# A change to a kernel

A Trainium2 kernel in raw Bass. Each change is traced through the code before it is run; then its result is given, and at the end why.

## The inputs

From the reference program:

~~~python
kernel_name = 'mk_conv_preact_d2_conv_nchw256_f6e5a5'
~~~

The reference program's inputs, by name, type and shape:

~~~text
x: float32 [1, 256, 96, 96]
L0_conv_Wq: float32 [256, 256]
L0_conv_bq: float32 [256]
L0_conv_Wk: float32 [256, 256]
L0_conv_bk: float32 [256]
L0_conv_Wv: float32 [256, 256]
L0_conv_bv: float32 [256]
L1_conv_Wc: float32 [256, 256]
L1_conv_bc: float32 [256]
L1_conv_Woff: float32 [4, 2, 256]
L1_conv_boff: float32 [4, 2]
L1_conv_Wwt: float32 [4, 256]
L1_conv_bwt: float32 [4]
~~~

## The kernel

This version passes the check below. Parts that the changes do not touch are left out, as marked.

~~~python
import itertools
from contextlib import ExitStack
import numpy as np
import concourse.bass as bass
from concourse import mybir
F32 = mybir.dt.float32
BF16 = mybir.dt.bfloat16
F32R = mybir.dt.float32r
U32 = mybir.dt.uint32
ALU = mybir.AluOpType
ACT = mybir.ActivationFunctionType
AX_X = mybir.AxisListType.X
ds = bass.ds
P = 128
C, H, W = 256, 96, 96
HW = H * W
CB = C // P
NT = HW // P
# ... lines 19 to 21 left out
HEADS = 4
NFLOW = 3 * HEADS
NPROJ = C + NFLOW
LEVELS = 255.0
ROUND = 1.5 * 2.0 ** 23
CHUNK = 512
NCH = HW // CHUNK
# ... lines 29 to 96 left out
def build(nc, x, WqT, bq, WvT, bv, WpT, bp, out):
# ... lines 98 to 100 left out
    out_c = out.rearrange("a (t p) h w -> p (a t) (h w)", p=P)
    table = nc.dram_tensor("table", (HW + W, 2 * C), F32, kind="Internal").ap()
    with ExitStack() as ctx:
        def sb(name, shape, dt=F32):
            return ctx.enter_context(nc.sbuf_tensor(name, shape, dt))
        def sem(name):
            return ctx.enter_context(nc.semaphore(name))
        ps = ctx.enter_context(nc.psum_tensor("ps", [P, 8, CHUNK], F32))
        xs = sb("xs", [P, CB, HW])
        ident = sb("ident", [P, P])
# ... lines 111 to 138 left out
        with ExitStack() as c0:
# ... lines 140 to 149 left out
            early = sb0("early", [P, 4 * C])
# ... lines 151 to 160 left out
            with ExitStack() as c1:
# ... lines 162 to 213 left out
                with nc.Block(no_gpsimd_drain=True) as block:
                    @block.sync
                    def _(sp):
                        for t in range(CB):
                            first = 0
                            for i, n in enumerate(PIECES[t]):
                                here = slice(first * CHUNK, (first + n) * CHUNK)
                                sp.dma_start(xs[:, t, here], x_c[t][:, here]).then_inc(x_landed[t][i], 16)
                                first += n
                            if t == 0:
                                sp.dma_start(group[:, :], k_["group"]).then_inc(c_landed, 16)
                                sp.dma_start(wv[:, :, :], WvT.rearrange("(t p) n -> p t n", p=P)).then_inc(w_landed, 16)
                                sp.dma_start(column("bvp"), bv).then_inc(w_landed, 16)
                        sp.dma_start(ana[:, :, :], k_["ana"].bitcast(BF16)).then_inc(ana_landed, 16)
                        sp.dma_start(identb[:, :], k_["identb"].bitcast(BF16)).then_inc(bq_landed, 16)
                        sp.dma_start(wq[:, :, :], WqT.rearrange("(t p) n -> p t n", p=P)).then_inc(bq_landed, 16)
                        sp.dma_start(wp[:, :, :], WpT.rearrange("(t p) n -> p t n", p=P)).then_inc(bq_landed, 16)
                        sp.dma_start(pick, k_["pick"].bitcast(BF16)).then_inc(bq_landed, 16)
                        for r in range(3):
                            sp.dma_start(bq3[r:r + 1, :], bq.rearrange("(a n) -> a n", a=1)).then_inc(bq_landed, 16)
                        sp.dma_start(column("eye3")[0:3, :], k_["ident"][0:3, 0:3]).then_inc(bq_landed, 16)
                        sp.dma_start(ident[:, :], k_["ident"]).then_inc(bq_landed, 16)
                        sp.dma_start(sel, k_["sel"]).then_inc(sel_landed, 16)
                        sp.wait_ge(bq_landed, 16 * 9)
                        sp.wait_ge(ana_landed, 16)
                    @block.vector
                    def _(dve):
# ... lines 241 to 246 left out
                        def chunk_stats(t):
                            j = 0
                            for i, n in enumerate(PIECES[t]):
                                dve.wait_ge(x_landed[t][i], 16)
                                for _ in range(n):
                                    V.bn_stats(stats[:, t, j, :], xs[:, t, j * CHUNK:(j + 1) * CHUNK]).then_inc(stats_done, 1)
# ... lines 253 to 373 left out
                    def _(act):
                        S = nc.scalar
# ... lines 376 to 414 left out
                        def two_steps(t, pair):
                            nxt = (t, pair + 1) if pair + 1 < half else (t + 1, 0)
                            for u in range(2):
                                act.wait_ge(abs_free, t * NQ + 2 * pair + u + CB * NQ + 1)
# ... lines 419 to 428 left out
                    def _(pe):
                        T = nc.tensor
# ... lines 431 to 479 left out
                        def v_quarter(n, chunk, i):
                            if i == 0:
                                pe.wait_ge(v_free, n + 2)
                            h, kb = i // 2, i % 2
# ... lines 484 to 514 left out
            with ExitStack() as c3:
                SLOTS = 3
                stage_all = sb0("stage", [P, SLOTS, 4 * C])
# ... lines 518 to 526 left out
                LAG = 4
# ... lines 528 to 546 left out
                parts_ready = sem("parts_ready")
# ... lines 548 to 566 left out
                stored = [sem(f"stored{i}") for i in range(SLOTS)]
# ... lines 568 to 570 left out
                LATE_V = EARLY_V + STEP_V
# ... lines 572 to 575 left out
                def sb3(name, shape, dt=F32):
                    return c3.enter_context(nc.sbuf_tensor(name, shape, dt))
                QUAD = 4 * C
                FLOWS = slice(C, C + 2 * HEADS)
                HEADS_COLS = slice(C, NPROJ)
                PAIRS = NT // 2
                BY_HEAD = ((3, 3, 2, 2), (3, 2, 2, 2), (3, 3, 3, 3), (3, 3, 3, 2))
                def kind(t):
                    return t % 2 + (2 if t >= NT - 2 else 0)
                ON_DVE = [[(k, q) for k in range(HEADS) for q in range(n[k])] for n in BY_HEAD]
                ON_PE = [[(k, q) for k in range(HEADS) for q in range(4) if (k, q) not in mine] for mine in ON_DVE]
                ND = [len(mine) for mine in ON_DVE]
                NP = [len(mine) for mine in ON_PE]
                HALF = 5
                TURNS = []
                for t in range(NT + 1):
                    rest = [(t - 1, n) for n in range(HALF, ND[kind(t - 1)])] if t > 0 else []
                    first = [(t, n) for n in range(HALF)] if t < NT else []
                    both = itertools.zip_longest(rest, first)
                    TURNS.append([a for two in both for a in two if a is not None])
                PLACE = {a: i for i, a in enumerate(itertools.chain(*TURNS))}
                SIZES = [1, 3, 8] + [12] * 5
                MOST = max(SIZES)
                FIRST = [sum(SIZES[:g]) for g in range(len(SIZES))]
                assert sum(SIZES) == NT
                GROUP_OF = [g for g, n in enumerate(SIZES) for _ in range(n)]
                UP_FRONT = 3
                FLOWS_AHEAD = 20
                weights = sb3("weights", [P, NT, HEADS, 4])
                wsum = sb3("wsum", [P, NT])
                index = sb3("index", [P, NT, HEADS], U32)
                wps = sb3("wps", [P, CB, NPROJ])
                mg_wide = sb3("mg_wide", [P, CB, P])
                first_x = late_first[:, :].rearrange("p (c n) -> p c n", c=CB)
                bias = sb3("bias", [P, C])
                pos = sb3("pos", [P, MOST, NFLOW])
                low = sb3("low", [P, MOST, 2 * HEADS])
                base = sb3("base", [P, MOST, 2 * HEADS])
                off = sb3("off", [P, MOST, 2 * HEADS])
                row = sb3("row", [P, MOST, HEADS])
                tent = sb3("tent", [P, 2, MOST, 2 * HEADS])
                top = sb3("top", [P, MOST])
                expo = sb3("expo", [P, MOST, HEADS])
                total = sb3("total", [P, MOST])
                share = sb3("share", [P, MOST])
# ... lines 621 to 650 stand in the diff
                sample = [pick_mask[:, 0:CB * 2 * P].rearrange("p (c n) -> p c n", c=CB), sb3("sample1", [P, CB, 2 * P])[:, :, :]]
                grid_landed = sem("grid_landed")
                mean1_in = sem("mean1_in")
                mean1_out = sem("mean1_out")
                var1_in = sem("var1_in")
# ... lines 656 to 664 left out
                flow_psum = sem("flow_psum")
                flow_taken = sem("flow_taken")
                off_ready = sem("off_ready")
                index_ready = sem("index_ready")
                dist_ready = sem("dist_ready")
                tent_ready = sem("tent_ready")
# ... lines 671 to 688 stand in the diff
                def flow_bank(g):
                    return (1, 4, 5)[g] if g < UP_FRONT else 7
                def added_by(t, n):
                    return PLACE[t, n] + 1
                def last_of_head(t, k):
# ... lines 694 to 699 stand in the diff
                        sp.wait_ge(parts_ready, 2)
                        sp.dma_start(bias_row[:, :], bp.rearrange("(a n) -> a n", a=1).broadcast_to([P, NPROJ])).then_inc(grid_landed, 16)
                        sp.dma_start(grid[:, :, :], k_["grid"]).then_inc(grid_landed, 16)
                        sp.wait_ge(zeros_ready, 1)
                        sp.dma_start(table[0:W, 0:C], zeros).then_inc(edges_stored, 16)
                        sp.dma_start(table[HW:HW + W, C:2 * C], zeros).then_inc(edges_stored, 16)
                        def store(n):
                            u = n % SLOTS
                            for h in range(2):
                                sp.wait_ge(stage_ready, 2 * n + h + 1)
                                r = chunk_of(n) * CHUNK + h * 2 * P
                                sp.dma_start(table[r + W:r + W + 2 * P, 0:C].rearrange("(a p) c -> p a c", p=P),
                                             stage[u][h]).then_inc(stored[u], 16)
                                sp.dma_start(table[r:r + 2 * P, C:2 * C].rearrange("(a p) c -> p a c", p=P),
                                             stage[u][h]).then_inc(stored[u], 16)
                        for n in range(NCH):
                            store(n)
# ... lines 717 to 729 stand in the diff
                        def biased_grid():
                            pool.wait_ge(grid_landed, 32)
                            nc.gpsimd.tensor_scalar(bias_row[:, FLOWS], bias_row[:, FLOWS], W / (W - 1.0), 0.0, ALU.mult, ALU.add) \
                                .then_inc(bias_row_ready, 1)
                            pool.wait_ge(bias_row_ready, 1)
                            nc.gpsimd.tensor_tensor(grid[:, :, :], grid[:, :, :],
                                                    bias_row[:, None, HEADS_COLS].broadcast_to([P, NT, NFLOW]), ALU.add) \
                                .then_inc(grid_ready, 1)
                        for n in range(NCH + LAG):
                            if n + 2 < NCH:
                                pool.wait_ge(parts_ready, 2 * n + 2)
                                synthesis(n + 2)
                            if n == 2:
                                biased_grid()
                            if n < LAG:
                                continue
                            pool.wait_ge(y_ready, n - LAG + 1)
                            here = columns(n - LAG)
# ... lines 748 to 770 stand in the diff
                    @block.vector
                    def _(dve):
                        V = nc.vector
                        V.tensor_copy(coef[:, :], ps[0:STACK, 6, 0:CB * P]).then_inc(coef_ready, 1)
                        dve.wait_ge(summed, 1)
                        both = ps[0:STACK, 4, :].rearrange("p (a n) -> p a n", a=2)
                        link(dve, V.tensor_copy(stack[:, :, :], both))
                        r = slice(2 * ROWS, STACK)
# ... lines 779 to 819 left out
                        def stat(n):
                            for cb in range(CB):
                                dve.wait_ge(x1_ready, 2 * n + cb + 1)
                                V.bn_stats(stats[:, cb, n, :], xs[:, cb, columns(n)]).then_inc(stats1_done, 1)
# ... lines 824 to 841 left out
                        for t in range(CB):
                            dve.wait_ge(x1_ready, 2 * (NCH - 1) + t + 1)
                            V.bn_stats(stats[:, t, NCH - 1, :], xs[:, t, columns(NCH - 1)]).then_inc(stats1_done, 1)
# ... lines 845 to 855 left out
                        for t in range(CB):
                            V.tensor_scalar(first_x[:, t, :], xs[:, t, 0:P], column("mg")[:, t:t + 1], None,
# ... lines 858 to 860 left out
                        V.tensor_tensor(wps[:, :, HEADS_COLS], wp[:, :, HEADS_COLS],
                                        column("rstd1")[:, :, None].broadcast_to([P, CB, NFLOW]), ALU.mult).then_inc(wps_ready, 1)
# ... lines 863 to 869 left out
                        def locate(g):
                            n, t0 = SIZES[g], FIRST[g]
                            r = slice(0, n)
                            dve.wait_ge(flow_psum, t0 + n)
                            both = ps[:, flow_bank(g), 0:n * NFLOW].rearrange("p (t f) -> p t f", f=NFLOW)
                            V.tensor_tensor(pos[:, r, :], both, grid[:, t0:t0 + n, :], ALU.add).then_inc(flow_taken, 1)
                            dve.wait_ge(flow_taken, g + 1)
                            at = pos[:, r, 0:2 * HEADS]
                            below = mark(V.tensor_scalar(low[:, r, :], at, -0.5, 0.0, ALU.add, ALU.max))
# ... lines 879 to 883 left out
                            V.tensor_scalar(index[:, t0:t0 + n, :], row[:, r, :], float(W), None, ALU.add).then_inc(index_ready, 1)
                            V.tensor_tensor(off[:, r, :], low[:, r, :], at, ALU.subtract).then_inc(off_ready, 1)
                        def soften(g):
                            n = SIZES[g]
                            r = slice(0, n)
                            logit = pos[:, r, 2 * HEADS:NFLOW]
                            link(dve, V.tensor_reduce(top[:, r], logit, AX_X, ALU.max))
                            V.tensor_tensor(expo[:, r, :], logit, top[:, r, None].broadcast_to([P, n, HEADS]), ALU.subtract) \
                                .then_inc(expo_in, 1)
                        def weigh(g):
                            n, t0 = SIZES[g], FIRST[g]
                            r = slice(0, n)
# ... lines 896 to 898 left out
                            link(dve, V.tensor_tensor(expo[:, r, :], expo[:, r, :], share[:, r, None].broadcast_to([P, n, HEADS]),
# ... lines 900 to 904 left out
                            for i in range(2):
                                for j in range(2):
                                    ins = V.tensor_tensor(weights[:, t0:t0 + n, :, 2 * i + j], pairs_of(tent[:, i, r, :], 0),
                                                          wy[:, j, r, :], ALU.mult)
                            link(dve, ins)
                            V.tensor_reduce(wsum[:, t0:t0 + n], weights[:, t0:t0 + n, :, :].rearrange("p t k q -> p t (k q)"),
                                            AX_X, ALU.add).then_inc(weights_ready, 1)
                        to_all = ps[:, 2, None, HEADS_COLS]
                        def shift(a, b):
                            return V.tensor_tensor(grid[:, a:b, :], to_all.broadcast_to([P, b - a, NFLOW]), grid[:, a:b, :], ALU.add)
                        up_front = FIRST[UP_FRONT]
# ... lines 916 to 922 left out
                        for t in range(CB):
                            V.tensor_scalar(wps[:, t, 0:C], wp[:, t, 0:C], column("rstd1")[:, t:t + 1], None,
# ... lines 925 to 928 left out
                        link(dve, shift(up_front, NT))
                        locate(2)
                        soften(2)
                        weigh(2)
                        def add(t, n):
                            p, i = t // 2, t % 2
# ... lines 935 to 948 stand in the diff
                                V.tensor_scalar(to, corner, weight, None, ALU.mult).then_inc(added, 1)
                            else:
                                dve.wait_ge(added, added_by(t, n - 1))
                                V.scalar_tensor_tensor(to, corner, weight, ps[:, DVE_SUM, i * C:(i + 1) * C],
# ... lines 953 to 959 stand in the diff
                        def result(p):
                            dve.wait_ge(projected, p + 1)
                            here = xs[:, :, p * 2 * P:(p + 1) * 2 * P]
                            V.tensor_tensor(here, ps[:, PROJECT[p % 2], :].rearrange("p (c n) -> p c n", c=CB), here,
                                            ALU.add).then_inc(out_ready, 1)
                        for p in range(PAIRS):
                            for g in range(UP_FRONT, len(SIZES)):
                                if max(FIRST[g] // 2 - 4, 0) == p:
# ... lines 968 to 973 left out
                            if p == LAST:
                                result(p - 3)
                            for g in range(UP_FRONT, len(SIZES)):
                                if FIRST[g] // 2 - 3 == p:
# ... lines 978 to 981 left out
                            if p == LAST:
                                result(p - 2)
                            elif p >= 3:
                                result(p - 3)
                        for a in TURNS[NT]:
                            add(*a)
                        join(NT - 1)
                        result(LAST - 1)
                        for i in range(2):
                            dve.wait_ge(projected, LAST + 1 + i)
                            here = xs[:, :, (NT - 2 + i) * P:(NT - 1 + i) * P]
                            V.tensor_tensor(here, ps[:, LAST_PROJECT[i], 0:2 * P].rearrange("p (c n) -> p c n", c=CB), here,
                                            ALU.add).then_inc(out_ready, 1)
                    @block.scalar
                    def _(act):
                        S = nc.scalar
                        def v_out(i):
                            chunk, bank = LATE_V[i]
                            act.wait_ge(late_v_psum, i + 1)
                            S.activation(v[:, 1, chunk * CHUNK:(chunk + 1) * CHUNK], ps[:, bank, :], ACT.Identity,
                                         bias=column("bvp")[:, 1:2]).then_inc(late_v_out, 1)
                        def square(n, cb):
                            act.wait_ge(parts_ready, 2 * n + cb + 1)
                            if n >= 1:
                                act.wait_ge(s2_ready, 2 * (n - 1) + cb + 1)
                            S.activation(sq_ring[cb][:, :], ps[:, 2 * cb, :], ACT.Square, scale=1.0 / HW)
                            S.activation(ps[:, 2 * cb + 1, :], ps[:, 2 * cb + 1, :], ACT.Square, scale=1.0 / HW) \
                                .then_inc(sq_ready, 1)
                        def root(n, cb):
                            act.wait_ge(s2_ready, 2 * n + cb + 1)
                            S.activation(s2_ring[n % 2][cb][:, :], s2_ring[n % 2][cb][:, :], ACT.Sqrt).then_inc(root_ready, 1)
                        def mask_out(r):
                            act.wait_ge(m_turned, r + 1)
                            S.copy(mask[0:SPLITS * BLOCKS, :], ps[0:SPLITS * BLOCKS, 5, 0:CHUNK // 2].bitcast(BF16)) \
                                .then_inc(mask_ready, 1)
                        def fill(n):
                            act.wait_ge(max_done, 2 * (n - 1) + 1)
                            S.copy(ps[:, 4, :], bias_q[:, :]).then_inc(bias_filled, 1)
                        def leave(n, h):
                            act.wait_ge(x1_turned, 2 * n + h + 1)
                            if h == 0 and n >= SLOTS:
                                act.wait_ge(stored[n % SLOTS], 64 * (n // SLOTS))
                            S.copy(stage[n % SLOTS][h].rearrange("p a c -> p (a c)"), ps[:, 6 + h, :]).then_inc(stage_ready, 1)
                        act.wait_ge(bias_psum, 1)
                        S.copy(bias_q[:, :], ps[:, 1, :]).then_inc(bias_kept, 1)
# ... lines 1027 to 1055 left out
                        S.activation(column("std"), ps[:, 3, 0:2], ACT.Sqrt, bias=column("eps")).then_inc(std1_out, 1)
                        def tents(g):
                            r = slice(0, SIZES[g])
# ... lines 1059 to 1061 left out
                            S.activation(tent[:, 0, r, :], off[:, r, :], ACT.Abs).then_inc(dist_ready, 1)
                            S.activation(tent[:, 1, r, :], off[:, r, :], ACT.Abs, bias=column("one")).then_inc(dist_ready, 1)
                            act.wait_ge(expo_in, g + 1)
                            S.activation(expo[:, r, :], expo[:, r, :], ACT.Exp).then_inc(expo_out, 1)
                            act.wait_ge(dist_ready, 2 * g + 2)
                            S.activation(tent[:, :, r, :], tent[:, :, r, :], ACT.Relu, scale=-1.0, bias=column("one")) \
                                .then_inc(tent_ready, 1)
                        def diags(t):
# ... lines 1070 to 1076 stand in the diff
                        def diag_sums(t):
                            if t >= DIAGS:
                                act.wait_ge(projected, (t - DIAGS) // 2 + 1)
                            S.activation(diag_sum[t % DIAGS], ident[:, :], ACT.Copy, scale=wsum[:, t:t + 1]).then_inc(sum_ready, 1)
                        def keep(p):
                            act.wait_ge(turned, p + 1)
                            if p >= 2:
                                act.wait_ge(projected, p - 1)
                            S.copy(sample[p % 2].rearrange("p c n -> p (c n)"), ps[:, TURNED[p % 2], :]).then_inc(sample_ready, 1)
                        for g in range(UP_FRONT):
                            tents(g)
                            if g < 2:
                                diags(g)
                        for p in range(PAIRS):
                            for g in range(UP_FRONT, len(SIZES)):
                                if max(FIRST[g] // 2 - 4, 0) == p:
                                    tents(g)
                            if p + 1 < PAIRS:
                                for t in range(2 * p + 2, 2 * p + 4):
                                    diags(t)
                            if p >= 1:
                                keep(p - 1)
                                for t in range(2 * p - 2, 2 * p):
                                    diag_sums(t)
                        for t in range(NT - 2, NT):
                            diag_sums(t)
                        for i in range(2):
                            act.wait_ge(turned, LAST + 1 + i)
                            if i == 0:
                                act.wait_ge(projected, LAST - 1)
                            S.copy(sample[LAST % 2][:, :, i * P:(i + 1) * P],
                                   ps[:, LAST_TURNED[i], 0:2 * P].rearrange("p (c n) -> p c n", c=CB)).then_inc(sample_ready, 1)
                    @block.tensor
                    def _(pe):
                        T = nc.tensor
                        def v_unit(i):
                            chunk, bank = LATE_V[i]
                            if i >= 2:
                                pe.wait_ge(late_v_out, i - 1)
                            for kb in range(CB):
                                m = T.matmul(ps[:, bank, :], wvs[:, kb, P:2 * P], xs[:, kb, chunk * CHUNK:(chunk + 1) * CHUNK],
                                             start=kb == 0, stop=kb == CB - 1)
                            m.then_inc(late_v_psum, 1)
                        def bias_rows(bank):
                            return T.matmul(ps[:, bank, :].rearrange("p (a c) -> p a c", a=2), ones[:, :],
                                            bqs[:, None, :].broadcast_to([P, 2, C]), start=True, stop=True)
                        def parts(n):
# ... lines 1124 to 1126 left out
                            for cb in range(CB):
                                if n >= 1:
                                    pe.wait_ge(s2_ready, 2 * (n - 1) + cb + 1)
                                for i in range(2):
                                    m = T.matmul(ps[:, 2 * cb + i, :], stack[:, i, cb * P:(cb + 1) * P], syn_ring[n % 2],
                                                 start=True, stop=True)
                                m.then_inc(parts_ready, 1)
                        def queries(n, h):
# ... lines 1135 to 1141 left out
                            for i in range(2 * h, 2 * h + 2):
                                o = ps[:, 4 + h, (i % 2) * C:(i % 2 + 1) * C]
                                for kb in range(CB):
                                    m = T.matmul(o, s2_ring[n % 2][kb][:, i * P:(i + 1) * P], wq[:, kb, :], start=False,
                                                 stop=kb == CB - 1, skip_group_check=True)
                            m.then_inc(q_ready, 1)
                        def mask_turn(r):
                            pe.wait_ge(m_ready, r + 1)
                            o = ps[0:SPLITS * BLOCKS, 5, 0:CHUNK // 2].bitcast(BF16)
                            for i in range(TPC):
                                m = T.transpose(o[:, i * P:(i + 1) * P], m_p[:, i, :, :].rearrange("p s b -> p (s b)"), identb[:, :])
                            m.then_inc(m_turned, 1)
                        def spread(n):
# ... lines 1155 to 1159 left out
                            elif n >= 2:
                                pe.wait_ge(stage_ready, 2 * (n - 2) + 2)
                            elif n == 1:
                                pe.wait_ge(y_ready, 1)
                            elif n == 0:
                                pe.wait_ge(late_v_out, len(LATE_V))
                            for cb in range(CB):
                                m = T.matmul(ps[:, spread_banks(n)[cb], :], pick[:, n % 3, cb * P:(cb + 1) * P], mask,
                                             start=True, stop=True)
                            m.then_inc(mask_psum, 1)
                        def turn(n):
# ... lines 1171 to 1173 left out
                            for h in range(2):
                                if n >= NCH - LAG - 1:
                                    pe.wait_ge(stage_ready, 2 * (n - 1) + h + 1)
                                for a in range(2):
                                    for cb in range(CB):
                                        at = chunk_of(n) * CHUNK + (2 * h + a) * P
                                        m = T.transpose(ps[:, 6 + h, a * C + cb * P:a * C + (cb + 1) * P],
                                                        xs[:, cb, at:at + P], ident[:, :])
# ... lines 1182 to 1185 left out
                        for i in range(2):
                            m = T.matmul(ps[0:STACK, 4, i * C:(i + 1) * C], sel[:, i, :], coef[:, :], start=True, stop=True)
# ... lines 1188 to 1193 left out
                        for n in range(NCH):
# ... lines 1195 to 1198 left out
                            elif n < len(STEP_V):
# ... lines 1200 to 1212 left out
                            spread(n)
                        for n in range(NCH - LAG, NCH):
                            turn(n)
                        pe.wait_ge(mean1_in, CB)
                        T.matmul(ps[:, 0, 0:2], group[:, :], column("mv").rearrange("p (t k) -> p k t", k=2)[:, 0, :],
# ... lines 1218 to 1223 stand in the diff
                            if i == 0 and g >= UP_FRONT:
                                if g == UP_FRONT:
# ... lines 1226 to 1235 stand in the diff
                                m = T.matmul(o, mg_wide[:, kb, :], wps[:, kb, cols], start=kb == 0, stop=kb == CB - 1 and not row)
                            if row:
                                m = T.matmul(o, ones_row[0:1, :], bias_row[0:1, cols], start=False, stop=True)
                            m.then_inc(bias_out, 1)
                        pe.wait_ge(first_ready, CB)
                        pe.wait_ge(wps_ready, 1)
                        for kb in range(CB):
                            m = T.matmul(ps[:, flow_bank(0), 0:NFLOW], first_x[:, kb, :], wps[:, kb, HEADS_COLS], start=kb == 0,
                                         stop=kb == CB - 1)
                        m.then_inc(flow_psum, 1)
                        pe.wait_ge(wide_ready, 1 + CB)
                        broadcast_bias(HEADS_COLS, 2, False)
                        pe.wait_ge(x1_ready, 2 * NCH)
                        for t in range(1, FLOWS_AHEAD):
                            flows(t)
                            if t == FIRST[1] + SIZES[1] - 1:
# ... lines 1252 to 1291 stand in the diff
                                pe.wait_ge(sample_ready, LAST - 1)
                            for cb in range(CB):
                                m = T.transpose(ps[:, LAST_TURNED[i], cb * P:(cb + 1) * P], sums[LAST % 2][:, i, cb * P:(cb + 1) * P],
                                                ident[:, :])
                            m.then_inc(turned, 1)
                        def last_project(i):
                            pe.wait_ge(sample_ready, LAST + 1 + i)
                            if i == 0:
                                pe.wait_ge(out_ready, LAST - 1)
                                pe.wait_ge(sum_ready, NT)
                            else:
                                pe.wait_ge(flow_taken, len(SIZES))
                            for cb in range(CB):
                                o = ps[:, LAST_PROJECT[i], cb * P:(cb + 1) * P]
                                for kb in range(CB):
                                    T.matmul(o, wps[:, kb, cb * P:(cb + 1) * P], sample[LAST % 2][:, kb, i * P:(i + 1) * P],
                                             start=kb == 0, stop=False)
                                m = T.matmul(o, bias[:, cb * P:(cb + 1) * P], diag_sum[(NT - 2 + i) % DIAGS], start=False, stop=True)
# ... lines 1310 to 1332 stand in the diff
def kernel(**inputs):
    import concourse.bacc as _bacc
    from concourse import mybir as _mybir
    from concourse.bass_utils import run_bass_kernel_spmd as _run
    g = {n: np.asarray(a) for n, a in inputs.items()}
    laid = {
        "x": g["x"],
        "WqT": g["L0_conv_Wq"].T, "bq": g["L0_conv_bq"],
        "WvT": g["L0_conv_Wv"].T, "bv": g["L0_conv_bv"].reshape(CB, P).T,
        "WpT": np.concatenate([g["L1_conv_Wc"], g["L1_conv_Woff"].reshape(2 * HEADS, C), g["L1_conv_Wwt"]]).T,
# ... lines 1343 to 1346 left out
    for name, a in laid.items():
        a = np.ascontiguousarray(a)
        arrays[f"in_{name}_dram"] = a
        args.append(nc.dram_tensor(f"in_{name}_dram", a.shape, _mybir.dt.from_np(a.dtype), kind="ExternalInput").ap())
    args.append(nc.dram_tensor("out_0_dram", (1, C, H, W), _mybir.dt.from_np(np.dtype("float32")),
                               kind="ExternalOutput").ap())
# ... lines 1353 to 1355 left out
~~~

## The check

Each version is built for the chip and then run in the instruction-level simulator with its race detector on. The run must end, and the outputs must be finite and agree with the reference within bounds. A version can fail by a data race, a semaphore race, a deadlock, NaN or inf, wrong values, a read of memory that it has not written, or a refusal by the build. The simulator fills memory that was never written with NaN and refuses most reads of bytes that still belong to an earlier tile.

## Change 1, to the kernel above

~~~diff
--- before.py
+++ after.py
@@ -621,30 +621,15 @@
                 wy = sb3("wy", [P, 2, MOST, HEADS])
                 DIAGS = 4
                 assert max(NP) < 8
-                MORE = 3
-                more = sb3("more", [P, MORE, QUAD])
                 v_flat = v[:, :, :].rearrange("p c n -> p (c n)")
                 places = [v_flat[:, i * QUAD:(i + 1) * QUAD] for i in range(CB * HW // QUAD)]
-                places += [stage_all[:, i, :] for i in range(SLOTS)] + [more[:, i, :] for i in range(MORE)] + [early[:, :]]
-                DONE_PAIRS = QUAD // (2 * P)
-                DONE_GROUPS = PAIRS // DONE_PAIRS
-                places += [xs[:, cb, i * QUAD:(i + 1) * QUAD] for i in range(DONE_GROUPS) for cb in range(CB)]
-                FIRST_DONE = len(places) - DONE_GROUPS * CB
-                JOINS = [2 * DONE_PAIRS * i + 22 for i in range(DONE_GROUPS)]
-                turn_of = list(range(DIAGS, FIRST_DONE))
-                uses = [0] * len(places)
-                held_by = [None] * len(places)
-                place_of, use_of, earlier = {}, {}, {}
-                for t in range(NT):
-                    if t in JOINS:
-                        i = FIRST_DONE + JOINS.index(t) * CB
-                        turn_of[0:0] = range(i, i + CB)
-                    for k in range(HEADS):
-                        a = turn_of.pop(0)
-                        turn_of.append(a)
-                        uses[a] += 1
-                        place_of[t, k], use_of[t, k], earlier[t, k] = a, uses[a], held_by[a]
-                        held_by[a] = (t, k)
+                places += [stage_all[:, i, :] for i in range(2)]
+                RING = 4
+                assert len(places) == DIAGS + RING * HEADS
+                def place_of(t, k):
+                    return DIAGS + t % RING * HEADS + k
+                def use_of(t):
+                    return t // RING + 1
                 diag = [[a[:, n * P:(n + 1) * P] for n in range(max(NP))] for a in places[:DIAGS]]
                 diag_sum = [a[:, 7 * P:8 * P] for a in places[:DIAGS]]
                 sums = [wq[:, :, :], wvs[:, :, :]]
@@ -671,18 +656,17 @@
                 expo_in = sem("expo_in")
                 expo_out = sem("expo_out")
                 weights_ready = sem("weights_ready")
-                landed = {i: sem(f"landed{i}") for i in range(len(places)) if uses[i]}
+                landed = {i: sem(f"landed{i}") for i in range(DIAGS, len(places))}
                 added = sem("added")
                 diag_ready = sem("diag_ready")
                 sum_ready = sem("sum_ready")
-                combined = sem("combined")
+                used = sem("used")
                 joined = sem("joined")
                 turned = sem("turned")
                 sample_ready = sem("sample_ready")
                 projected = sem("projected")
                 out_ready = sem("out_ready")
-                written = [sem(f"written{i}") for i in range(DONE_GROUPS)]
-                more_filled = sem("more_filled")
+                written = sem("written")
                 PE_SUM, DVE_SUM, TURNED, PROJECT = (0, 1), 2, (3, 4), (5, 6)
                 LAST = PAIRS - 1
                 LAST_TURNED, LAST_PROJECT = (TURNED[LAST % 2], PE_SUM[0]), (PROJECT[LAST % 2], 7)
@@ -694,6 +678,8 @@
                     return max(n for n, (head, _) in enumerate(ON_DVE[kind(t)]) if head == k)
                 def diags_by(t):
                     return sum(NP[kind(i)] for i in range(t + 1))
+                def used_by(t, k):
+                    return t * HEADS + k + 1
                 with nc.Block(no_gpsimd_drain=True) as block:
                     @block.sync
                     def _(sp):
@@ -717,13 +703,12 @@
                         for p in range(LAST):
                             sp.wait_ge(out_ready, p + 1)
                             sp.dma_start(out_c[:, :, p * 2 * P:(p + 1) * 2 * P], xs[:, :, p * 2 * P:(p + 1) * 2 * P]) \
-                                .then_inc(written[p // DONE_PAIRS], 16)
+                                .then_inc(written, 16)
                         for i in range(2):
                             sp.wait_ge(out_ready, LAST + 1 + i)
                             here = slice((NT - 2 + i) * P, (NT - 1 + i) * P)
-                            sp.dma_start(out_c[:, :, here], xs[:, :, here]).then_inc(written[LAST // DONE_PAIRS], 16)
-                        for i in range(DONE_GROUPS):
-                            sp.wait_ge(written[i], 16 * (DONE_PAIRS + (i == LAST // DONE_PAIRS)))
+                            sp.dma_start(out_c[:, :, here], xs[:, :, here]).then_inc(written, 16)
+                        sp.wait_ge(written, 16 * (PAIRS + 1))
                     @block.gpsimd
                     def _(pool):
                         nc.gpsimd.memset(zeros, 0.0).then_inc(zeros_ready, 1)
@@ -748,23 +733,17 @@
                             for cb in range(CB):
                                 nc.gpsimd.tensor_tensor(xs[:, cb, here], xs[:, cb, here], v[:, cb, here], ALU.add) \
                                     .then_inc(x1_ready, 1)
-                        nc.gpsimd.memset(more[:, :, :], 0.0).then_inc(more_filled, 1)
-                        pool.wait_ge(parts_ready, 2 * NCH)
-                        nc.gpsimd.memset(early[:, :], 0.0).then_inc(more_filled, 1)
                         for u in range(len(stored)):
                             pool.wait_ge(stored[u], 64 * (NCH // len(stored)))
                         pool.wait_ge(edges_stored, 32)
-                        pool.wait_ge(more_filled, 2)
                         for t in range(NT):
                             if t in FIRST:
                                 pool.wait_ge(index_ready, GROUP_OF[t] + 1)
                             for k in range(HEADS):
-                                a = place_of[t, k]
-                                if earlier[t, k]:
-                                    pool.wait_ge(added, added_by(earlier[t, k][0], last_of_head(*earlier[t, k])))
-                                    pool.wait_ge(combined, earlier[t, k][0] + 1)
-                                elif a >= FIRST_DONE:
-                                    pool.wait_ge(written[(a - FIRST_DONE) // CB], 16 * DONE_PAIRS)
+                                a = place_of(t, k)
+                                if t >= RING:
+                                    pool.wait_ge(added, added_by(t - RING, last_of_head(t - RING, k)))
+                                    pool.wait_ge(used, used_by(t - RING, k))
                                 nc.gpsimd.indirect_dma_start(places[a], None, table,
                                                              bass.IndirectOffsetOnAxis(ap=index[:, t, k:k + 1], axis=0)) \
                                     .then_inc(landed[a], 16)
@@ -935,14 +914,14 @@
                             mine = ON_DVE[kind(t)]
                             k, q = mine[n]
                             if n == 0 or mine[n - 1][0] != k:
-                                dve.wait_ge(landed[place_of[t, k]], 16 * use_of[t, k])
+                                dve.wait_ge(landed[place_of(t, k)], 16 * use_of(t))
                             if n == len(mine) - 1:
                                 if p >= 2:
                                     dve.wait_ge(turned, p - 1)
                                 to = sums[p % 2][:, i, :]
                             else:
                                 to = ps[:, DVE_SUM, i * C:(i + 1) * C]
-                            corner, weight = places[place_of[t, k]][:, q * C:(q + 1) * C], weights[:, t, k, q:q + 1]
+                            corner, weight = places[place_of(t, k)][:, q * C:(q + 1) * C], weights[:, t, k, q:q + 1]
                             if n == 0:
                                 if p >= 1:
                                     dve.wait_ge(added, added_by(t - 2, ND[kind(t - 2)] - 1))
@@ -953,7 +932,7 @@
                                                        ALU.mult, ALU.add).then_inc(added, 1)
                         def join(t):
                             p, i = t // 2, t % 2
-                            dve.wait_ge(combined, t + 1)
+                            dve.wait_ge(used, used_by(t, HEADS - 1))
                             dve.wait_ge(added, added_by(t, ND[kind(t)] - 1))
                             V.tensor_tensor(sums[p % 2][:, i, :], ps[:, PE_SUM[i], 0:C], sums[p % 2][:, i, :], ALU.add) \
                                 .then_inc(joined, 1)
@@ -1070,7 +1049,7 @@
                             if t in FIRST:
                                 act.wait_ge(weights_ready, GROUP_OF[t] + 1)
                             if t >= DIAGS:
-                                act.wait_ge(combined, t - DIAGS + 1)
+                                act.wait_ge(used, used_by(t - DIAGS, HEADS - 1))
                             for n, (k, q) in enumerate(ON_PE[kind(t)]):
                                 S.activation(diag[t % DIAGS][n], ident[:, :], ACT.Copy, scale=weights[:, t, k, q:q + 1]) \
                                     .then_inc(diag_ready, 1)
@@ -1218,6 +1197,11 @@
                                  start=True, stop=True).then_inc(mean1_out, 1)
                         pe.wait_ge(var1_in, 1)
                         T.matmul(ps[:, 3, 0:2], group[:, :], column("e"), start=True, stop=True).then_inc(var1_out, 1)
+                        def flow_of(tile, bank, place):
+                            for kb in range(CB):
+                                m = T.matmul(ps[:, bank, ds(place, NFLOW)], xs[:, kb, ds(tile, P)], wps[:, kb, C:NPROJ],
+                                             start=kb == 0, stop=kb == CB - 1)
+                            m.then_inc(flow_psum, 1)
                         def flows(t):
                             g = GROUP_OF[t]
                             i = t - FIRST[g]
@@ -1226,10 +1210,7 @@
                                     pe.wait_ge(stage_ready, 2 * NCH)
                                 else:
                                     pe.wait_ge(flow_taken, g)
-                            for kb in range(CB):
-                                m = T.matmul(ps[:, flow_bank(g), i * NFLOW:(i + 1) * NFLOW], xs[:, kb, t * P:(t + 1) * P],
-                                             wps[:, kb, C:NPROJ], start=kb == 0, stop=kb == CB - 1)
-                            m.then_inc(flow_psum, 1)
+                            flow_of(t * P, flow_bank(g), i * NFLOW)
                         def broadcast_bias(cols, bank, row):
                             o = ps[:, bank, cols]
                             for kb in range(CB):
@@ -1252,40 +1233,45 @@
                                 pe.wait_ge(wps_ready, 1 + CB)
                                 pe.wait_ge(bias_row_ready, 1)
                                 broadcast_bias(slice(0, C), 3, True)
-                        def combine(t):
-                            i = t % 2
-                            pe.wait_ge(diag_ready, diags_by(t))
-                            if t >= 2:
-                                pe.wait_ge(joined, t - 1)
-                            mine = ON_PE[kind(t)]
+                        NP_PAIR = NP[0] + NP[1]
+                        def combine(at, u, i, mine, first=False):
+                            pe.wait_ge(diag_ready, at(NP_PAIR, len(mine) if i == 0 else NP_PAIR - NP[1] + len(mine)))
+                            if not first:
+                                pe.wait_ge(joined, at(2, i - 1))
                             for n, (k, q) in enumerate(mine):
+                                a = place_of(2 * u + i, k)
                                 if n == 0 or mine[n - 1][0] != k:
-                                    pe.wait_ge(landed[place_of[t, k]], 16 * use_of[t, k])
-                                m = T.matmul(ps[:, PE_SUM[i], 0:C], diag[t % DIAGS][n], places[place_of[t, k]][:, q * C:(q + 1) * C],
+                                    pe.wait_ge(landed[a], at(8, 16 - 8 * u))
+                                m = T.matmul(ps[:, PE_SUM[i], 0:C], diag[2 * u + i][n], places[a][:, q * C:(q + 1) * C],
                                              start=n == 0, stop=n == len(mine) - 1)
-                            m.then_inc(combined, 1)
-                        def transpose(p):
-                            pe.wait_ge(joined, 2 * p + 2)
-                            if p >= 2:
-                                pe.wait_ge(sample_ready, p - 1)
+                                if n == len(mine) - 1 or mine[n + 1][0] != k:
+                                    m.then_inc(used, 1)
+                        def transpose(at, u, full=True):
+                            pe.wait_ge(joined, at(2, 2))
+                            if full:
+                                pe.wait_ge(sample_ready, at(1, -1))
                             for i in range(2):
                                 for cb in range(CB):
                                     a = cb * 2 * P + i * P
-                                    m = T.transpose(ps[:, TURNED[p % 2], a:a + P], sums[p % 2][:, i, cb * P:(cb + 1) * P], ident[:, :])
+                                    m = T.transpose(ps[:, TURNED[u], a:a + P], sums[u][:, i, cb * P:(cb + 1) * P], ident[:, :])
                             m.then_inc(turned, 1)
-                        def project(p):
-                            pe.wait_ge(sample_ready, p + 1)
-                            if p >= 2:
-                                pe.wait_ge(out_ready, p - 1)
-                            pe.wait_ge(sum_ready, 2 * p + 2)
+                        def project(at, u, full=True):
+                            pe.wait_ge(sample_ready, at(1, 1))
+                            if full:
+                                pe.wait_ge(out_ready, at(1, -1))
+                            pe.wait_ge(sum_ready, at(2, 2))
                             for cb in range(CB):
-                                o = ps[:, PROJECT[p % 2], cb * 2 * P:(cb + 1) * 2 * P]
+                                o = ps[:, PROJECT[u], cb * 2 * P:(cb + 1) * 2 * P]
                                 for kb in range(CB):
-                                    T.matmul(o, wps[:, kb, cb * P:(cb + 1) * P], sample[p % 2][:, kb, :], start=kb == 0, stop=False)
+                                    T.matmul(o, wps[:, kb, cb * P:(cb + 1) * P], sample[u][:, kb, :], start=kb == 0, stop=False)
                                 for i in range(2):
                                     m = T.matmul(o[:, i * P:(i + 1) * P], bias[:, cb * P:(cb + 1) * P],
-                                                 diag_sum[(2 * p + i) % DIAGS], start=False, stop=i == 1)
+                                                 diag_sum[2 * u + i], start=False, stop=i == 1)
                             m.then_inc(projected, 1)
+                        def pair(p):
+                            return lambda a, b: a * p + b
+                        def back(at, n):
+                            return lambda a, b: at(a, b - a * n)
                         def last_transpose(i):
                             pe.wait_ge(joined, NT - 1 + i)
                             if i == 0:
@@ -1310,23 +1296,46 @@
                             m.then_inc(projected, 1)
                         pe.wait_ge(bias_ready, 1)
                         pe.wait_ge(wps_ready, 1 + CB)
-                        for p in range(LAST):
-                            combine(2 * p)
-                            if p >= 3:
-                                project(p - 3)
-                            combine(2 * p + 1)
-                            if p == LAST - 1:
-                                project(p - 2)
-                            for t in range(2 * p + FLOWS_AHEAD, min(2 * p + FLOWS_AHEAD + 2, NT)):
-                                flows(t)
-                            if p >= 1:
-                                transpose(p - 1)
-                        combine(NT - 2)
-                        project(LAST - 2)
-                        transpose(LAST - 1)
-                        combine(NT - 1)
+                        def one_pair(at, u, make_flows, p=None):
+                            early_on = p is not None and p < 5
+                            combine(at, u, 0, ON_PE[0], first=p == 0)
+                            if p is None or p >= 3:
+                                project(back(at, 3), 1 - u, full=not early_on)
+                            combine(at, u, 1, ON_PE[1], first=p == 0)
+                            make_flows()
+                            if p is None or p >= 1:
+                                transpose(back(at, 1), 1 - u, full=not (p is not None and p < 3))
+                        ROLLED = (FIRST[5] - FLOWS_AHEAD) // 2
+                        NO_FLOWS = (NT - FLOWS_AHEAD) // 2
+                        assert (ROLLED - FIRST[4] // 2 + FLOWS_AHEAD // 2) % (MOST // 2) == 0 and ROLLED % 2 == 0 and NO_FLOWS % 2 == 0
+                        for p in range(ROLLED):
+                            t = 2 * p + FLOWS_AHEAD
+                            one_pair(pair(p), p % 2, lambda: [flows(t + i) for i in range(2)], p)
+                        with pe.Fori(0, (NO_FLOWS - ROLLED) // (MOST // 2)) as turn_of_group:
+                            with pe.Fori(0, MOST // 4) as two:
+                                for u in range(2):
+                                    def at(a, b):
+                                        return turn_of_group * (a * MOST // 2) + two * (2 * a) + (a * (ROLLED + u) + b)
+                                    def later_flows():
+                                        if u == 0:
+                                            pe.wait_ge(flow_taken, turn_of_group + 5)
+                                        for i in range(2):
+                                            flow_of(at(2 * P, (FLOWS_AHEAD + i) * P), flow_bank(5), two * (4 * NFLOW) + (2 * u + i) * NFLOW)
+                                    one_pair(at, u, later_flows)
+                        with pe.Fori(0, (LAST - 1 - NO_FLOWS) // 2) as two:
+                            for u in range(2):
+                                def at(a, b):
+                                    return two * (2 * a) + (a * (NO_FLOWS + u) + b)
+                                one_pair(at, u, lambda: None)
+                        now = pair(LAST - 1)
+                        one_pair(now, 0, lambda: project(back(now, 2), 0))
+                        now = pair(LAST)
+                        combine(now, 1, 0, ON_PE[2])
+                        project(back(now, 2), 1)
+                        transpose(back(now, 1), 0)
+                        combine(now, 1, 1, ON_PE[3])
                         last_transpose(0)
-                        project(LAST - 1)
+                        project(back(now, 1), 0)
                         last_project(0)
                         last_transpose(1)
                         last_project(1)
~~~

### Trace

1. The diff, hunk by hunk.
 - Places: `more`, `early` and the xs places go. `places` becomes 18 pieces of v plus stage slots 0 and 1, and `place_of(t, k)` and `use_of(t)` become formulas over a ring of 4 tiles.
 - Semaphores: `combined` becomes `used` (per head), `written` becomes one semaphore, `more_filled` goes.
 - `used_by` is added.
 - sync: stores count into the single `written`.
 - pool: memsets and their waits go, and gathers wait on `added` and `used`.
 - vector: `add` and `join` use the new names.
 - scalar: `diags` waits on `used`.
 - tensor: `flow_of` with `ds`; `combine`, `transpose` and `project` take an `at` function; the pair loop becomes unrolled pairs, two `Fori` nests and a hand-written tail.

2. Places. NT = 72, CB*HW/QUAD = 18432/1024 = 18, plus 2 gives 20 = DIAGS + 4*4, so the assert holds. `place_of` runs over 4..19 and the diags hold 0..3. Tile 5, head 2 gives 4+4+2 = 10, use 2. Tile 71 gives 16..19, use 18. All these bytes are v or stage, written in earlier work. The removed memsets and `parts_ready` wait concerned only `more` and `early`, which no gather touches now. Memory shrinks.

3. Does every head really increment `used`? BY_HEAD gives per-head PE corners (1,1,2,2), (1,2,2,2), (1,1,1,1), (1,1,1,2). None is zero, so each tile gives 4 increments in head order, and `used_by(t, k)` = 4t+k+1 is exact. NP = [6, 7, 4, 5], below 8. Closed by `if n == len(mine) - 1 or mine[n + 1][0] != k`.

4. Gather reuse. Tile 4, head 0 waits `added` at tile 0's last head-0 corner and `used` >= 1. Both readers of place 4 are then finished, and both had already waited for `landed[4]` >= 16. The next increments therefore cannot feed an old wait. Stage places are also guarded by `pool.wait_ge(stored[u], 64 * ...)`, kept for all three slots.

5. `written`: 35 stores plus 2 make 37 DMAs, and `16 * (PAIRS + 1)` = 592 = 16*37. A wait for the full total needs all of them landed. No gather reads or writes xs any more, so the per-group semaphores are not missed.

6. Loop bounds. FIRST = 0,1,4,12,24,36,48,60. ROLLED = (36-20)/2 = 8 and NO_FLOWS = 26. The assert is (8-12+10)%6 = 0, with both values even. The first nest covers 3 turns times 3 times 2 = 18 pairs, 8..25. The second covers (34-26)/2 = 4 trips, pairs 26..33. Pairs 34 and 35 are written out.

7. Flows in the nest. Pair 8, u = 0: tile 36, place 0, wait `flow_taken` >= 5, where group 5 needs 5. Middle, turn 1, two 1, u 1: p = 8+6+2+1 = 17, tile 54; group 6 starts at 48, offset 6, and place = 48+24 = 72 = 6*12. Last: pair 25, i = 1 gives tile 71, place 132. All match the old code.

8. The waits in `combine`, steady part. `landed` is at(8, 16-8u): p = 17, u = 1 gives 136+8 = 144 = 16*9, and use_of(34) = 9. `joined` is 2p+i-1 = t-1. `diag_ready` is 13p+6 for i = 0 and 13p + (13-7+7) = 13p+13 for i = 1, equal to `diags_by(t)` while the tile kinds are 0 and 1.

9. `project` and `transpose`. `early_on` drops the `out_ready` wait for projected pairs 0 and 1 only (p = 3, 4), and `full` is false for transposed pairs 0 and 1. `back(at, 3)` with 1-u keeps the parity. Pair 34 projects 31 and 32 and transposes 33; pair 35 projects 33, transposes 34, and projects 34 later. The order is that of the old code.

10. Does the `diag_ready` formula hold in the tail, where the kinds change?
 - `combine(now, 1, 0, ON_PE[2])`: p = 35, value 13*35 + 4 = 459. Scalar has made 455 for tiles 0..69 and 4 for tile 70, so 459 is reached.
 - `combine(now, 1, 1, ON_PE[3])`: value 13*35 + (NP_PAIR - NP[1] + 5) = 455 + (13-7+5) = 466.
 - The term `NP_PAIR - NP[1]` is NP[0] = 6, but the even tile of this pair is kind 2 with NP[2] = 4.
 - The supply is one increment per entry of `ON_PE[kind(t)]` in `diags(t)`: 455 + 4 + 5 = 464.

11. Can anything else lift `diag_ready` to 466? `diag_sums` increments `sum_ready`. The `diags` loop appears whole in the diff, and the last `diags` call is for t = 71. The former wait `diags_by(71)` = 464 used exactly that total. So TensorE stops at 466 with the semaphore at 464.

12. Consequence. The four final `used` increments never come. Vector's `join(71)` waits `used` >= 288 and sees 284. `joined` stays at 71, `last_transpose(0)` is not issued, and `sample_ready`, `projected` and `out_ready` stop. Sync waits for ever on `out_ready` for the last tiles. This does not depend on timing.

13. Remaining places, for something met sooner. Scalar's `diags(t)` waits `used_by(t-4, 3)`, all four heads, before rewriting the diag tile. `join` waits the last head's `used`, which follows the tile's final matmul; the PSUM note says matmuls complete in program order, so the bank is complete. `two` and `turn_of_group` are used as loop values in `wait_ge` and `ds`; how the builder lowers them is not visible, and nothing printed makes them illegal.

14. Weighing. The ring, the rolled offsets and the reuse waits check out, and no unordered access was found. The last odd tile's wait of 466 against 464 is certain on every schedule and is the only fault met. The forecast is that the run should stall at the last `combine`.

Verdict before the run: it deadlocks (chance of passing: 3 in 100).

### Result

The version was refused by the build.

~~~text
AssertionError: a register-held lhsT / LDWEIGHTS address is not supported with float32 operands
  line 1324, in _: one_pair(at, u, later_flows)
  line 1305, in one_pair: make_flows()
  line 1323, in later_flows: flow_of(at(2 * P, (FLOWS_AHEAD + i) * P), flow_bank(5), two * (4 * NFLOW) + (2 * u + i) * NFLOW)
  line 1202, in flow_of: m = T.matmul(ps[:, bank, ds(place, NFLOW)], xs[:, kb, ds(tile, P)], wps[:, kb, C:NPROJ],
~~~

## Trying a fix

The message refuses a float32 stationary operand at a register-held address. `flow_of` passes `xs[:, kb, ds(tile, P)]` as lhsT, and `later_flows` makes `tile` from `turn_of_group` and `two`. The change set this off by moving the flows into the `Fori` nest; the old `flows(t)` used plain numbers. Other matmuls and transposes in the loops take numbered slices of `diag`, `wps`, `bias`, `diag_sum` and `sums`. A repair can give the flows fixed addresses. Issuing each group's 12 flows by `flows(t)` ahead of that group's six pairs does so and keeps those pairs rolled, without a copy buffer or new semaphores. The build stopped before running, so step 10's fault is still there: 466 is awaited where 464 are made. The last odd tile must count `NP[2]` before its own five.

~~~diff
--- before.py
+++ after.py
@@ -1236,5 +1236,6 @@
                         NP_PAIR = NP[0] + NP[1]
                         def combine(at, u, i, mine, first=False):
-                            pe.wait_ge(diag_ready, at(NP_PAIR, len(mine) if i == 0 else NP_PAIR - NP[1] + len(mine)))
+                            before = 0 if i == 0 else NP[2] if mine is ON_PE[3] else NP[0]
+                            pe.wait_ge(diag_ready, at(NP_PAIR, before + len(mine)))
                             if not first:
                                 pe.wait_ge(joined, at(2, i - 1))
@@ -1312,15 +1313,12 @@
                             t = 2 * p + FLOWS_AHEAD
                             one_pair(pair(p), p % 2, lambda: [flows(t + i) for i in range(2)], p)
-                        with pe.Fori(0, (NO_FLOWS - ROLLED) // (MOST // 2)) as turn_of_group:
+                        for turn_of_group in range((NO_FLOWS - ROLLED) // (MOST // 2)):
+                            for i in range(MOST):
+                                flows(FIRST[5 + turn_of_group] + i)
                             with pe.Fori(0, MOST // 4) as two:
                                 for u in range(2):
                                     def at(a, b):
-                                        return turn_of_group * (a * MOST // 2) + two * (2 * a) + (a * (ROLLED + u) + b)
-                                    def later_flows():
-                                        if u == 0:
-                                            pe.wait_ge(flow_taken, turn_of_group + 5)
-                                        for i in range(2):
-                                            flow_of(at(2 * P, (FLOWS_AHEAD + i) * P), flow_bank(5), two * (4 * NFLOW) + (2 * u + i) * NFLOW)
-                                    one_pair(at, u, later_flows)
+                                        return two * (2 * a) + (a * (ROLLED + turn_of_group * (MOST // 2) + u) + b)
+                                    one_pair(at, u, lambda: None)
                         with pe.Fori(0, (LAST - 1 - NO_FLOWS) // 2) as two:
                             for u in range(2):
~~~

Tiles 36 to 71 are issued once each, 12 before pairs 8, 14 and 20, with `flow_taken` waits of 5, 6 and 7. Vector's `locate` of the group before stands at the start of the same pair and should need only earlier pairs, so the earlier wait should not deadlock. The final `diag_ready` value becomes 455 + 4 + 5 = 464. What remains uncertain is how the builder and race detector treat register-held waits in loops, and the left-out vector lines. Chance of passing: 77 in 100.

The patched version passed the check.

The run confirms that the build accepts the rolled pairs with fixed flow addresses and that the earlier `flow_taken` waits end, though not on a chip, as the version was not run there. The patch cures the fault but unrolls the outer `Fori` and gives up the flows' interleaving with the pairs. Copying tiles to a fixed buffer might also do, but would need ordering of its own. No run tested the 464 hunk alone. The forecast guessed at left-out vector lines.

## Why change 1 failed

The builder's rule, known here from the refusal alone, is that a float32 stationary operand needs an address fixed when the kernel is built; the unrolled Python loop had supplied one for every tile.

The second fault has its own rule: a closed-form count must add what the tiles before it really made. `diags_by(t)` summed `NP[kind(i)]` tile by tile, so it followed the change of kind in the last pair.

The trace in hindsight. Step 13 says "nothing printed makes them illegal"; that holds for what was printed before the run, but it gave no ground to pass over the form. The step lumped `wait_ge` values and `ds` offsets together and never sorted the `ds` uses by operand role. Step 7 checked the tile and place numbers and the `flow_taken` wait, and these hold, but not whether the operand form was allowed. The only other register offset in that matmul is on its output, `ds(place, NFLOW)`. The printed text did not give the builder's rule, but this one new operand form deserved to be the leading risk.

Steps 10 and 11 recount correctly. That fault is real in the code but was never run, since no program was built, and the patched version does not have it. Step 14's forecast of a stall is false, because the build refusal comes first and the trace had missed it; the stall that step 12 derives was never reached.

To carry over. When unrolled matmuls are rolled into a register loop, list for each operand whether its address now depends on the loop value; a float32 stationary operand must keep a static one in this builder. Recompute closed-form wait counts for the peeled tail as well.
